# A change to a kernel

A Trainium2 kernel in Tile for eight cores. Each change is traced through the code before it is run; then its result is given, and at the end why.

## The inputs

From the reference program:

~~~python
kernel_name = 'mk_prb_d2_jaxref_r8_f4cc2d'
~~~

The reference program's inputs, by name, type and shape, before any split over the cores:

~~~text
L0_attn_hidden_states: bfloat16 [1, 1024, 512]
L0_attn_q_a_w: bfloat16 [512, 192]
L0_attn_q_a_norm_w: bfloat16 [192]
L0_attn_q_b_w: bfloat16 [192, 6144]
L0_attn_kv_a_w: bfloat16 [512, 128]
L0_attn_kv_a_norm_w: bfloat16 [64]
L0_attn_kv_b_w: bfloat16 [64, 8192]
L0_attn_o_w: bfloat16 [4096, 512]
L0_attn_idx_wq_w: bfloat16 [512, 2048]
L0_attn_idx_wk_w: bfloat16 [512, 128]
L0_attn_idx_weights_w: bfloat16 [512, 16]
L0_ffn_w1: bfloat16 [1376, 512]
L0_ffn_w3: bfloat16 [1376, 512]
L0_ffn_w2: bfloat16 [512, 1376]
L0_ffn_lora_A1: bfloat16 [16, 512]
L0_ffn_lora_B1: bfloat16 [1376, 16]
L0_ffn_lora_A3: bfloat16 [16, 512]
L0_ffn_lora_B3: bfloat16 [1376, 16]
L0_ffn_lora_A2: bfloat16 [16, 1376]
L0_ffn_lora_B2: bfloat16 [512, 16]
L1_attn_Wq: bfloat16 [512, 512]
L1_attn_Wkv: bfloat16 [512, 256]
L1_attn_Wo: bfloat16 [512, 512]
L1_attn_bo: bfloat16 [512]
L1_ffn_inter_w: bfloat16 [512, 2048]
L1_ffn_inter_b: bfloat16 [2048]
L1_ffn_output_w: bfloat16 [2048, 512]
L1_ffn_output_b: bfloat16 [512]
~~~

## The kernel

This version passes the check below. Parts that the changes do not touch are left out, as marked.

~~~python
from statistics import NormalDist
import ml_dtypes
import numpy as np
import concourse.bass as bass
from concourse import mybir
BF = mybir.dt.bfloat16
F32 = mybir.dt.float32
H16 = mybir.dt.float16
A = mybir.AluOpType
AF = mybir.ActivationFunctionType
AX = mybir.AxisListType
ALL = ("core_a", "core_b", "hbm")
RG = [list(range(8))]
NI = 5
WIN = 20.0
Q0 = [0, 16, 32, 48, 64, 64, 96, 96]
CH = [(0,), (1,), (2,), (3,), (4, 5), (6, 7)]
def input_shard_spec():
    return {
        "L0_attn_q_b_w": (None, ALL),
        "L0_attn_kv_b_w": (None, ALL),
        "L0_attn_o_w": (ALL, None),
        "L0_ffn_w1": (ALL, None),
        "L0_ffn_w3": (ALL, None),
        "L0_ffn_w2": (ALL, None),
        "L0_ffn_lora_B1": (ALL, None),
        "L0_ffn_lora_B3": (ALL, None),
        "L0_ffn_lora_B2": (ALL, None),
    }
def _tables():
    p = np.arange(128)
    bft = np.zeros((8, 128, 1024 + 16 + 128), np.float32)
    f32t = np.zeros((8, 128, 160), np.float32)
    nd = NormalDist()
    inv = 1.0 / 10000.0 ** (np.arange(0, 64, 2, dtype=np.float32) / 64)
    for c in range(8):
        pos = 128 * (p // 16) + 16 * c + p % 16
        k = np.arange(1024)
        bft[c, :, 0:1024] = np.where(k[None, :] <= pos[:, None], 0.0, -1e30)
        bft[c, :, 1024:1040] = (p[:, None] <= 16 * c + np.arange(16)[None, :]).astype(np.float32)
        ang = pos[:, None].astype(np.float32) * inv[None, :].astype(np.float32)
        cs, sn = np.cos(ang), np.sin(ang)
        tab = np.concatenate([cs, cs, -sn, sn], 1)
        bft[c, :, 1040:1168] = tab
        f32t[c, :, 0:128] = tab
        for i in range(128):
            n = float(max(pos[i] + 1, 129))
            z = nd.inv_cdf(1.0 - min(127.5 / n, 0.97))
            f32t[c, i, 128] = 1.0 / (128.0 * (i // 16 + 1))
            f32t[c, i, 129] = z
            f32t[c, i, 130] = 1.0 / (n * nd.pdf(z))
        f32t[c, :, 131:131 + NI + 1] = WIN * 2.0 ** -np.arange(0, NI + 1)
        f32t[c, :, 140:148] = np.arange(8)
    n8 = np.arange(128)
    mg = np.zeros((128, 16, 32), np.float32)
    for g in range(16):
        for q in range(32):
            mg[:, g, q] = (q == 8 * (g % 4) + n8 % 8)
    cb = np.concatenate([np.eye(128, dtype=np.float32), mg.reshape(128, 512)], 1)
    b16 = ml_dtypes.bfloat16
    return bft.astype(b16), f32t, cb.astype(b16)
def kernel(tc, ins, outs):
    nc = tc.nc
    PE, V, S, G, SY = nc.tensor, nc.vector, nc.scalar, nc.gpsimd, nc.sync
    out = outs[0]
    bft_np, f32t_np, cb_np = _tables()
    d_bft = nc.inline_tensor(bft_np, name="tab_bf")
    d_f32 = nc.inline_tensor(f32t_np, name="tab_f32")
    d_cb = nc.inline_tensor(cb_np, name="tab_c")
    def I(n):
        return ins[n][tuple(slice(None) for _ in ins[n].shape)]
    with tc.sbuf_pool(name="sb", bufs=1) as sb, tc.psum_pool(name="pS", bufs=2) as pS, tc.psum_pool(name="pA", bufs=4) as pA, tc.manual_schedule():
        TAGS = {"wiq": "big", "evo": "big", "wf2": "big", "ew13": "big2", "wf1": "big2", "eq0": "e8a", "wo1": "e8a", "eq1": "e8b", "wqP": "e8b",
                "QT": "e8c", "Wg": "wg", "mvo": "wg", "eO": "e8c", "qpe": "f4a", "eB": "f4a", "q1": "f4b", "KV1": "f4b", "q2": "f4c", "V1": "f4c", "iqT": "P2", "hT": "wp",
                "w13": "f4e", "OT": "f4e", "mw13": "f3a", "gl": "f3a", "lA2": "f3b", "gT": "f3b", "jf": "f4g", "QT1": "f4g", "ixs": "f4h", "O1T": "f4h", "O1": "w2", "mB": "ikrow", "O0": "f4g",
                "sl1": "w2", "mw2": "kb", "bi": "wo0", "bo2": "kb", "wkv1": "lA", "bft": "f5", "wq1": "f5", "ixb": "f2a", "x1": "f2a", "jb": "f2b", "mask": "f2b",
                "xn": "f1a", "x2": "f1a", "mq0": "f1b", "xn1": "f1b", "mq1": "f1c", "x1T": "f1c", "x1h": "mk", "maskT": "mk", "gx": "e8c"}
        def t(shape, dt, name, tag=None, bufs=None):
            kw = {}
            tag = tag or TAGS.get(name)
            if tag:
                kw["tag"] = tag
            if bufs:
                kw["bufs"] = bufs
            return sb.tile(shape, dt, name=name, **kw)
        def psA(name="psa"):
            return pA.tile([128, 512], F32, name=name, tag="a")
        def psS(name="pss"):
            return pS.tile([128, 2, 512], F32, name=name, tag="s")
        def cpy(e, o, i):
            if e is S:
                S.activation(o, i, AF.Copy)
            else:
                e.tensor_copy(o, i)
        pid = SY.partition_id()
        xo = t([128, 512], BF, "xo")
        xsrc = I("L0_attn_hidden_states")[0].rearrange("(m c t) d -> c m t d", m=8, c=8)
        SY.dma_start(out=xo[:], in_=xsrc[bass.ds(pid, 1)])
        cb = t([128, 640], BF, "cb")
        S.dma_start(out=cb[:], in_=d_cb[:, :])
        ident = cb[:, 0:128]
        wp = t([128, 4, 448], BF, "wp")
        wiw = t([128, 4, 16], BF, "wiw")
# ... lines 104 to 107 left out
        S.dma_start(out=wp[:, :, 128:256], in_=I("L0_attn_idx_wk_w").rearrange("(k p) n -> p k n", p=128))
        SY.dma_start(out=wp[:, :, 0:128], in_=I("L0_attn_kv_a_w").rearrange("(k p) n -> p k n", p=128))
        S.dma_start(out=wiw[:], in_=I("L0_attn_idx_weights_w").rearrange("(k p) n -> p k n", p=128))
        SY.dma_start(out=wp[:, :, 256:448], in_=I("L0_attn_q_a_w").rearrange("(k p) n -> p k n", p=128))
        f32t = t([128, 160], F32, "f32t")
        SY.dma_start(out=f32t[:], in_=d_f32[:, :, :][bass.ds(pid, 1)])
        wiq = t([128, 4, 2048], BF, "wiq")
        wiqs = I("L0_attn_idx_wq_w").rearrange("(k p) n -> p k n", p=128)
        for b in range(4):
            SY.dma_start(out=wiq[:, :, 512 * b:512 * b + 512], in_=wiqs[:, :, 512 * b:512 * b + 512])
        w13 = t([86, 2, 2, 512], BF, "w13")
        lA = t([16, 2, 512], BF, "lA")
        lB = t([86, 2, 2, 16], BF, "lB")
        for i, n in enumerate(["L0_ffn_w1", "L0_ffn_w3"]):
            SY.dma_start(out=w13[:, i], in_=I(n).rearrange("(a p) d -> p a d", p=86))
        lA2 = t([16, 1376], BF, "lA2")
        lB2 = t([64, 16], BF, "lB2")
        w2 = t([64, 1376], BF, "w2")
        SY.dma_start(out=w2[:], in_=I("L0_ffn_w2"))
        qb0 = t([128, 768], BF, "qb0")
        qb1 = t([64, 768], BF, "qb1")
# ... lines 129 to 132 left out
        G.dma_start(out=qb0[:], in_=I("L0_attn_q_b_w")[0:128, :])
        G.dma_start(out=qb1[:], in_=I("L0_attn_q_b_w")[128:192, :])
        G.dma_start(out=kb[:], in_=I("L0_attn_kv_b_w"))
        G.dma_start(out=nq0[:], in_=I("L0_attn_q_a_norm_w")[0:128].unsqueeze(1))
        G.dma_start(out=nq1[:], in_=I("L0_attn_q_a_norm_w")[128:192].unsqueeze(1))
        G.dma_start(out=nkv[:], in_=I("L0_attn_kv_a_norm_w").unsqueeze(1))
# ... lines 139 to 141 left out
        G.dma_start(out=lA2[:], in_=I("L0_ffn_lora_A2"))
        G.dma_start(out=lB2[:], in_=I("L0_ffn_lora_B2"))
        bft = t([128, 1168], BF, "bft")
        SY.dma_start(out=bft[:], in_=d_bft[:, :, :][bass.ds(pid, 1)])
        cbias = bft[:, 0:1024]
        wo0 = t([128, 4, 512], BF, "wo0")
        SY.dma_start(out=wo0[:], in_=I("L0_attn_o_w").rearrange("(h p) n -> p h n", p=128))
        ones = t([128, 128], BF, "ones")
        G.memset(ones[:], 1.0)
        cap = t([128, 1], F32, "cap")
        G.memset(cap[:], 3e38)
        G.memset(cap[0:16, :], -1e29)
        zero16 = t([128, 272], BF, "zero16")
        G.memset(zero16[:], 0.0)
# ... lines 156 to 158 left out
        G.tensor_copy(wie[:].rearrange("p k n e -> p (k n) e"), wiw[:].rearrange("p k n -> p (k n)").unsqueeze(2).broadcast_to([128, 64, 8]))
        def allgather(dst, src, stream):
            with tc.collective(replica_groups=RG, shared_outs=[dst], sems=1, stream=stream) as cc:
                (rs,) = cc.sems
                inc = cc.remote_dma_broadcast_einops(dst, src, remote_sem=rs, repeat="R p f -> S p R f")
                cc.wait_inc(rs, inc, acquire=[dst])
        def ln_stats(x, tag):
            st = t([128, 6], F32, "st" + tag)
            mv = t([128, 2], F32, "mv" + tag)
            r = t([128, 2], F32, "r" + tag)
            V.bn_stats(st[:], x)
            V.bn_aggr(mv[:], st[:])
            S.activation(r[:, 0:1], mv[:, 1:2], AF.Sqrt, bias=eps[:])
            V.reciprocal(r[:, 1:2], r[:, 0:1])
            return mv[:, 0:1], r[:, 1:2]
        def rms(x, n, tag):
            j = t([128, n], BF, "rj" + tag)
            r = t([128, 3], F32, "rr" + tag)
            S.activation(j[:], x, AF.Square, accum_out=r[:, 0:1])
            S.activation(r[:, 1:2], r[:, 0:1], AF.Sqrt, scale=1.0 / n, bias=eps[:])
            V.reciprocal(r[:, 2:3], r[:, 1:2])
            return r[:, 2:3]
        def transpose4(src, dst, e=V):
            ps = psA()
            for k in range(4):
                PE.matmul(ps[:, 128 * k:128 * k + 128], lhsT=src[:, 128 * k:128 * k + 128], rhs=ident, start=True, stop=True)
            cpy(e, dst[:].rearrange("p k q -> p (k q)"), ps[:])
# ... lines 186 to 190 left out
        def heat(n):
            pw = psS("pw")
            for i in range(n):
                PE.matmul(pw[:, 0, 0:272], lhsT=zero16[:, 0:128], rhs=zero16[:], start=True, stop=True)
        def heatA(n):
            pw = psA("pw")
            for i in range(n):
                PE.matmul(pw[:, 0:272], lhsT=zero16[:, 0:128], rhs=zero16[:], start=True, stop=True)
# ... lines 199 to 234 left out
        def iq_head(hq):
            ps = psA()
            for hh in range(4):
                h = 4 * hq + hh
                for k in range(4):
                    for i, xx in enumerate((xnT, xlT)):
                        PE.matmul(ps[:, 128 * hh:128 * hh + 128], lhsT=wiq[:, k, 128 * h:128 * h + 128], rhs=xx[:, k, :], start=k + i == 0, stop=k + i == 4)
            return ps
        def iq_evac(hq, ps):
            pv = ps[:].rearrange("p (h g e) -> p g h e", h=4, e=8)
            hs = slice(4 * hq, 4 * hq + 4)
            S.activation(iqT[:, 0, :, hs, :], pv, AF.Copy)
            V.tensor_tensor(iqT[:, 1, :, hs, :], pv, iqT[:, 0, :, hs, :], A.subtract)
        p0 = iq_head(0)
        ps = psA()
# ... lines 250 to 257 left out
        ps = psA()
# ... lines 259 to 266 left out
        ps = psA()
# ... lines 268 to 283 left out
        ps = psA()
# ... lines 285 to 288 left out
        for src, dst in ((qb0, mq0), (qb1, mq1)):
# ... lines 290 to 303 left out
        ps = psA()
# ... lines 305 to 312 left out
        KTL = t([128, 8, 128], H16, "KTL")
        KTP = t([128, 8, 128], H16, "KTP")
# ... lines 315 to 323 left out
        RB = [t([128, 4, 1024], F32, "RB%d" % i, tag="P%d" % i) for i in range(2)]
        slot = [0]
        def score(g, eng):
# ... lines 327 to 336 left out
            R = RB[(slot[0] // 4) % 2][:, slot[0] % 4, 0:n]
# ... lines 338 to 344 left out
        def wsum(batch):
            for b in range(2):
                for g, R in batch:
                    gb = g // 4
                    nn = min(512, 128 * (g // 2 + 1) - 512 * b)
                    if nn <= 0:
                        continue
                    PE.matmul(ix[b][32 * gb:32 * gb + 32, 0:nn], lhsT=Wg[:, g, :], rhs=R[:, 512 * b:512 * b + nn], start=False, stop=False, tile_position=(0, 32 * gb), skip_group_check=True)
# ... lines 353 to 355 left out
        def lora_t():
            ps = psA()
            for i in range(2):
                for a in range(2):
                    PE.matmul(ps[0:16, 172 * i + 86 * a:172 * i + 86 * a + 86], lhsT=lB[:, i, a, :], rhs=ident[0:86, 0:86], start=True, stop=True)
            PE.matmul(ps[0:16, 344:408], lhsT=lB2[:], rhs=ident[0:64, 0:64], start=True, stop=True)
            S.activation(lBT[:].rearrange("p a b -> p (a b)"), ps[0:16, 0:344], AF.Copy, scale=2.0)
            S.activation(lB2T[:], ps[0:16, 344:408], AF.Copy, scale=2.0)
        def w13_piece(i, kp):
            ps = psA()
            for kk in range(2):
                k = 2 * kp + kk
                o = 172 * kk
                ks = slice(128 * k, 128 * k + 128)
                PE.matmul(ps[:, o:o + 172], lhsT=lA[:, i, ks], rhs=lBT[:, i, :], start=True, stop=False, skip_group_check=True)
                for a in range(2):
                    PE.matmul(ps[:, o + 86 * a:o + 86 * a + 86], lhsT=w13[:, i, a, ks], rhs=ident[0:86, 0:86], start=False, stop=True, skip_group_check=True)
            cpy(V if kp else S, mw13[:, i, 2 * kp:2 * kp + 2, :].rearrange("p k o -> p (k o)"), ps[:, 0:344])
        mw2 = t([128, 11, 64], H16, "mw2")
        S.activation(mw2[:, 10, :], ident[:, 0:64], AF.Copy, scale=0.0)
        def w2_piece(c):
            a0, a1 = ((0, 8), (8, 11))[c]
            ps = psA()
            for a in range(a0, a1):
                n = min(128, 1376 - 128 * a)
                o = ps[0:n, 64 * (a - a0):64 * (a - a0) + 64]
                PE.matmul(o, lhsT=lA2[:, 128 * a:128 * a + n], rhs=lB2T[:], start=True, stop=False, skip_group_check=True)
                PE.matmul(o, lhsT=w2[:, 128 * a:128 * a + n], rhs=ident[0:64, 0:64], start=False, stop=True, skip_group_check=True)
            if c == 0:
                S.activation(mw2[:, 0:8, :].rearrange("p a b -> p (a b)"), ps[:], AF.Copy)
            else:
                S.activation(mw2[:, 8:10, :].rearrange("p a b -> p (a b)"), ps[:, 0:128], AF.Copy)
                S.activation(mw2[0:96, 10, :], ps[0:96, 128:192], AF.Copy)
        ew13 = t([128, 8, 2, 4, 172], H16, "ew13")
        ew2 = t([128, 8, 11, 64], H16, "ew2")
        def w13_ag():
            allgather(ew13[:].rearrange("p r a b c -> p r (a b c)"), mw13[:].rearrange("p a b c -> p (a b c)"), "W13")
            allgather(ew2[:].rearrange("p r a b -> p r (a b)"), mw2[:].rearrange("p a b -> p (a b)"), "W2")
        C2b = bft[:, 1040:1104]
        S2b = bft[:, 1104:1168]
# ... lines 396 to 398 left out
        def qpe_mm():
            for c in range(4):
                ps = psA()
                o3 = ps[:].rearrange("p (r b) -> p r b", r=2)
                PE.matmul(o3, lhsT=qlT0[:], rhs=eq0[:, 2 * c:2 * c + 2, 1, :], start=True, stop=False)
                PE.matmul(o3, lhsT=qlT1[:], rhs=eq1[:, 2 * c:2 * c + 2, 1, :], start=False, stop=True)
                S.activation(qpe[:, 8 * c:8 * c + 8, :].rearrange("p h d -> p (h d)"), ps[:], AF.Copy)
        def rope():
            for c in range(2):
                hs = slice(16 * c, 16 * c + 16)
                V.tensor_tensor(q1[:, hs], qpe[:, hs], C2b.unsqueeze(1).broadcast_to([128, 16, 64]), A.mult)
                V.tensor_tensor(q2[:, hs, 0:32], qpe[:, hs, 32:64], S2b[:, 0:32].unsqueeze(1).broadcast_to([128, 16, 32]), A.mult)
                V.tensor_tensor(q2[:, hs, 32:64], qpe[:, hs, 0:32], S2b[:, 32:64].unsqueeze(1).broadcast_to([128, 16, 32]), A.mult)
                V.tensor_tensor(q1[:, hs], q1[:, hs], q2[:, hs], A.add)
        QT = t([128, 2, 16, 128], H16, "QT")
        def qt(hg, e=S):
            psl = psA("psl")
            psp = psA("psp")
            for p_ in range(4):
                c, o = 2 * hg + p_ // 2, 128 * (p_ % 2)
                sl = slice(128 * p_, 128 * p_ + 128)
                PE.matmul(psl[:, sl], lhsT=eq0[:, c, 0, o:o + 128], rhs=qlT0[:], start=True, stop=False)
                PE.matmul(psl[:, sl], lhsT=eq1[:, c, 0, o:o + 128], rhs=qlT1[:], start=False, stop=True)
                h = 8 * hg + 2 * p_
                PE.matmul(psp[:, sl], lhsT=q1[:, h:h + 2, :].rearrange("p h d -> p (h d)"), rhs=ident, start=True, stop=True)
            for i_, p_ in enumerate((psl, psp)):
                cpy(e, QT[:, i_, 4 * hg:4 * hg + 4, :].rearrange("p h q -> p (h q)"), p_[:])
        Vt = t([128, 8, 65], H16, "Vt")
        batches = [[15, 11, 7, 3], [14, 10, 6, 2], [13, 9, 5, 1], [12, 8, 4, 0]]
        pieces = {(0, 0): lora_t, (0, 2): lambda: w13_piece(0, 0), (0, 3): lambda: w13_piece(0, 1), (1, 2): lambda: w13_piece(1, 0),
                  (1, 3): lambda: w13_piece(1, 1), (2, 2): lambda: w2_piece(0), (2, 3): lambda: w2_piece(1)}
        prev = None
        for bi_, gs_ in enumerate(batches):
            cur = []
            for gi, g in enumerate(gs_):
                cur.append((g, score(g, (V, S, V, S)[gi] if bi_ % 2 else (S, V, S, V)[gi])))
                if gi == 1 and prev:
                    wsum(prev)
# ... lines 437 to 443 left out
                w13_ag()
        ps = psA()
        for j in range(8):
            PE.matmul(ps[:, 64 * j:64 * j + 64], lhsT=KTL[0:64, j, :], rhs=ident[0:64, 0:64], start=True, stop=True)
        S.activation(Vt[:, :, 0:64], ps[:].rearrange("p (j c) -> p j c", j=8), AF.Copy)
        G.memset(Vt[:, :, 64:65], 1.0)
        wsum(prev)
        x = t([128, 1024], F32, "ixs")
        xb = t([128, 1024], BF, "ixb")
        jb = t([128, 1024], BF, "jb")
        jf = t([128, 1024], F32, "jf")
        sm = t([128, 32], F32, "sm")
        for b in range(2):
            hb = slice(512 * b, 512 * b + 512)
            S.activation(jf[:, hb], ix[b][:], AF.Copy, accum_out=sm[:, b:b + 1])
            V.tensor_tensor(xb[:, hb], ix[b][:], cbias[:, hb], A.add)
        for b in range(2):
            hb = slice(512 * b, 512 * b + 512)
            S.activation(jf[:, hb], ix[b][:], AF.Square, accum_out=sm[:, 2 + b:3 + b])
            V.tensor_tensor(x[:, hb], ix[b][:], cbias[:, hb], A.add)
        def topk():
            V.tensor_tensor(sm[:, 4:6], sm[:, 0:4:2], sm[:, 1:4:2], A.add)
            V.tensor_scalar(sm[:, 4:6], sm[:, 4:6], f32t[:, 128:129], None, A.mult)
            V.scalar_tensor_tensor(sm[:, 6:7], sm[:, 4:5], sm[:, 4:5], sm[:, 5:6], A.mult, A.subtract)
            S.activation(sm[:, 7:8], sm[:, 6:7], AF.Sqrt, scale=-1.0, bias=eps[:])
            tt = t([128, 1], F32, "tt")
            V.scalar_tensor_tensor(tt[:], sm[:, 7:8], f32t[:, 129:130], sm[:, 4:5], A.mult, A.add)
            D = t([128, NI + 1], F32, "Dt")
            V.tensor_scalar(jb[:], xb[:], tt[:], 0.0, A.is_ge, A.add, accum_out=sm[:, 8:9])
            V.tensor_tensor(sm[:, 9:10], sm[:, 7:8], f32t[:, 130:131], A.mult)
            V.tensor_scalar(D[:], f32t[:, 131:131 + NI + 1], sm[:, 9:10], None, A.mult)
            V.tensor_scalar(sm[:, 8:9], sm[:, 8:9], -127.5, sm[:, 9:10], A.add, A.mult)
            V.tensor_tensor(tt[:], tt[:], sm[:, 8:9], A.add)
            for i in range(NI):
                V.tensor_scalar(jb[:], xb[:], tt[:], 0.0, A.is_ge, A.add, accum_out=sm[:, 5:6])
                V.tensor_scalar(sm[:, 6:7], sm[:, 5:6], 127.5, 0.5, A.is_ge, A.subtract)
                V.scalar_tensor_tensor(tt[:], D[:, i:i + 1], sm[:, 6:7], tt[:], A.mult, A.add)
            V.scalar_tensor_tensor(sm[:, 7:8], D[:, NI:NI + 1], 1.05, tt[:], A.mult, A.add)
            V.tensor_scalar(jb[:], xb[:], sm[:, 7:8], 0.0, A.is_ge, A.add, accum_out=sm[:, 8:9])
            V.scalar_tensor_tensor(jf[:], jb[:], -2e30, x[:], A.mult, A.add)
            V.max(sm[:, 16:24], jf[:])
            V.tensor_scalar(sm[:, 9:10], sm[:, 8:9], -1.0, 127.0, A.mult, A.add)
            V.scalar_tensor_tensor(sm[:, 24:32], f32t[:, 140:148], sm[:, 9:10], sm[:, 16:24], A.is_equal, A.mult, accum_out=sm[:, 10:11])
            V.tensor_scalar(sm[:, 11:12], sm[:, 10:11], cap[:], -1e29, A.min, A.max)
            mask = t([128, 1024], BF, "mask")
            V.tensor_scalar(mask[:], x[:], sm[:, 11:12], None, A.is_ge)
            return mask
        PT3 = [t([128, 2, 8, 4, 128], BF, "PT%d" % i, tag="P%d" % i) for i in range(3)]
        for i in (2, 0, 1):
            for j in range(1, 8):
                G.memset(PT3[i][:, :, j, :, 0:16 * j], 0.0)
        PH = [PT3[2], PT3[0], PT3[1], PT3[2]]
        qt(0)
        mask = topk()
        heat(14)
        def spack(ps, js):
            if len(js) == 1:
                w = 128 - Q0[js[0]]
                return [[ps[:, u, 0:4 * w].rearrange("p (h q) -> p h q", h=4) for u in range(2)]]
            w = 128 - Q0[js[0]]
            return [[ps[:, u, 4 * ji * w:4 * (ji + 1) * w].rearrange("p (h q) -> p h q", h=4) for u in range(2)] for ji in range(2)]
        def expall(P, ci, ps, scale):
            js = CH[ci]
            w = 128 - Q0[js[0]]
            if len(js) == 1:
                S.activation(P[:, :, js[0], :, Q0[js[0]]:128], ps[:, :, 0:4 * w].rearrange("p u (h q) -> p u h q", h=4), AF.Exp, scale=scale)
            else:
                S.activation(P[:, :, js[0]:js[0] + 2, :, Q0[js[0]]:128].rearrange("p u j h q -> p u (j h) q"),
                             ps[:, :, 0:8 * w].rearrange("p u (x q) -> p u x q", q=w), AF.Exp, scale=scale)
        def s0(hg, ci):
            ps = psS()
            pk = spack(ps, CH[ci])
            for ji, j in enumerate(CH[ci]):
                for i_, kk in enumerate((KTL, KTP)):
                    for u in range(2):
                        us = slice(64 * u, 64 * u + 64)
                        PE.matmul(pk[ji][u], lhsT=kk[us, j, :], rhs=QT[us, i_, 4 * hg:4 * hg + 4, Q0[j]:128], start=i_ == 0, stop=i_ == 1, tile_position=(64 * u, 0))
            expall(PH[hg], ci, ps, 192.0 ** -0.5)
        gl = t([128, 1376], H16, "gl")
        sl1 = t([128, 2, 344], F32, "sl1", tag="w2")
        def ffn0(c):
            p1 = psA("p1")
            p3 = psA("p3")
            for i, p_ in enumerate((p1, p3)):
                for k in range(4):
                    PE.matmul(p_[:, 0:344].rearrange("p (r o) -> p r o", r=2), lhsT=xnT[:, k, :], rhs=ew13[:, 2 * c:2 * c + 2, i, k, :], start=k == 0, stop=k == 3)
            cs = slice(344 * c, 344 * c + 344)
            S.activation(sl1[:, c % 2], p1[:, 0:344], AF.Tanh, scale=0.5)
            V.scalar_tensor_tensor(sl1[:, c % 2], sl1[:, c % 2], 1.0, p1[:, 0:344], A.add, A.mult)
            V.scalar_tensor_tensor(gl[:, cs], sl1[:, c % 2], 0.5, p3[:, 0:344], A.mult, A.mult)
        gT = t([128, 11, 128], H16, "gT")
        def gtr(c):
            a0, a1 = ((0, 4), (4, 8), (8, 11))[c]
            ps = psA()
            for a in range(a0, a1):
                n = min(128, 1376 - 128 * a)
                PE.matmul(ps[0:n, 128 * (a - a0):128 * (a - a0) + 128], lhsT=gl[:, 128 * a:128 * a + n], rhs=ident, start=True, stop=True)
            if c < 2:
                S.activation(gT[:, a0:a1, :].rearrange("p a b -> p (a b)"), ps[:], AF.Copy)
            else:
                S.activation(gT[:, 8:10, :].rearrange("p a b -> p (a b)"), ps[:, 0:256], AF.Copy)
                S.activation(gT[0:96, 10, :], ps[0:96, 256:384], AF.Copy)
        evo = t([128, 8, 2, 512], H16, "evo")
        def prep_vo():
            mvo = t([128, 2, 512], H16, "mvo")
            for pr in range(2):
                ps = psA()
                for hh in range(2):
                    PE.matmul(ps[64 * hh:64 * hh + 64, :], lhsT=kbT[:, 2 * pr + hh, 1, :], rhs=wo0[:, 2 * pr + hh, :], start=True, stop=True, tile_position=(0, 64 * hh))
                S.activation(mvo[:, pr, :], ps[:], AF.Copy)
            allgather(evo[:].rearrange("p r a b -> p r (a b)"), mvo[:].rearrange("p a b -> p (a b)"), "VO")
        for ci in range(6):
# ... lines 556 to 569 left out
        for b in range(2):
            ps = psA()
            for jj in range(4):
                j = 4 * b + jj
                PE.matmul(ps[:, 128 * jj:128 * jj + 128], lhsT=mask[:, 128 * j:128 * j + 128], rhs=ident, start=True, stop=True)
            cpy(V, maskT[:, 4 * b:4 * b + 4, :].rearrange("p j q -> p (j q)"), ps[:])
        def maskmul(hg):
            for j in range(8):
                e = G if j in (3, 6, 7) else V
                pv = PH[hg][:, :, j, :, Q0[j]:128]
                q_ = Q0[j]
                mv_ = maskT[:, j, q_:128].unsqueeze(1).unsqueeze(1).broadcast_to([128, 2, 4, 128 - q_])
                e.tensor_tensor(pv, pv, mv_, A.mult)
        O0 = t([128, 32, 64], H16, "O0")
        OT = t([128, 16, 128], H16, "OT")
        den = t([128, 2, 32], F32, "den")
        def pv0(hu):
            hg, u = hu // 2, hu % 2
            po = psA("po")
            for hh in range(4):
                for j in range(8):
                    PE.matmul(po[:, 65 * hh:65 * hh + 65], lhsT=PH[hg][:, u, j, hh], rhs=Vt[:, j, :], start=j == 0, stop=j == 7, skip_group_check=True)
            return po
        def norm0(hu, po):
            po3 = po[:, 0:260].rearrange("p (h c) -> p h c", h=4)
            h4 = slice(8 * (hu // 2) + hu % 2, 8 * (hu // 2) + 8, 2)
            V.reciprocal(den[:, 0, h4], po3[:, :, 64])
            V.tensor_tensor(O0[:, h4, :], po3[:, :, 0:64], den[:, 0, h4].unsqueeze(2).broadcast_to([128, 4, 64]), A.mult)
        def ot0(hg):
            ps = psA()
            for a in range(4):
                PE.matmul(ps[:, 128 * a:128 * a + 128], lhsT=O0[:, 8 * hg + 2 * a:8 * hg + 2 * a + 2, :].rearrange("p h c -> p (h c)"), rhs=ident, start=True, stop=True)
            S.activation(OT[:, 4 * hg:4 * hg + 4, :].rearrange("p a q -> p (a q)"), ps[:], AF.Copy)
        s0(2, 0)
        s0(2, 1)
        maskmul(0)
        s0(2, 2)
        ffn0(1)
        s0(2, 3)
        s0(2, 4)
        s0(2, 5)
        pa = pv0(0)
        pb = pv0(1)
        maskmul(1)
        s0(3, 0)
        s0(3, 1)
        norm0(0, pa)
        norm0(1, pb)
        maskmul(2)
        ffn0(2)
        s0(3, 2)
        s0(3, 3)
        pa = pv0(2)
        pb = pv0(3)
        ot0(0)
        norm0(2, pa)
        norm0(3, pb)
        s0(3, 4)
        s0(3, 5)
        ffn0(3)
        maskmul(3)
        pa = pv0(4)
        pb = pv0(5)
        ot0(1)
        norm0(4, pa)
        norm0(5, pb)
        gtr(0)
        gtr(1)
        gtr(2)
        y0 = psA("y0")
        def evo_mm(a0, a1, first, last):
            for a in range(a0, a1):
                PE.matmul(y0[:], lhsT=OT[:, a, :], rhs=evo[:, a // 2, a % 2, :], start=first and a == a0, stop=last and a == a1 - 1)
        evo_mm(0, 8, True, False)
        pa = pv0(6)
        pb = pv0(7)
        ot0(2)
        norm0(6, pa)
        norm0(7, pb)
        for a in range(11):
            n = min(128, 1376 - 128 * a)
            PE.matmul(y0[:].rearrange("p (r o) -> p r o", r=8), lhsT=gT[0:n, a, :], rhs=ew2[0:n, :, a, :], start=False, stop=False)
        ot0(3)
        evo_mm(8, 12, False, False)
        evo_mm(12, 16, False, True)
        heat(12)
        S.activation(dum[:], eps[:], AF.Sqrt)
        x1 = t([128, 512], F32, "x1")
        V.tensor_tensor(x1[:], y0[:], xo[:], A.add)
        wkv1 = t([128, 4, 256], BF, "wkv1")
        SY.dma_start(out=wkv1[:], in_=I("L1_attn_Wkv").rearrange("(k p) n -> p k n", p=128))
        wq1 = t([128, 4, 512], BF, "wq1")
        SY.dma_start(out=wq1[:], in_=I("L1_attn_Wq").rearrange("(k p) n -> p k n", p=128))
        bi = t([4, 4, 128], BF, "bi")
        SY.dma_start(out=bi[:], in_=I("L1_ffn_inter_b").rearrange("(c f n) -> f c n", f=4, n=128))
        bo2 = t([1, 2, 512], BF, "bo2")
        SY.dma_start(out=bo2[:, 0, :], in_=I("L1_attn_bo").unsqueeze(0))
        SY.dma_start(out=bo2[:, 1, :], in_=I("L1_ffn_output_b").unsqueeze(0))
        wo1 = t([128, 4, 512], BF, "wo1")
        SY.dma_start(out=wo1[:], in_=I("L1_attn_Wo").rearrange("(k p) n -> p k n", p=128))
        wf1 = t([128, 4, 2048], BF, "wf1")
        SY.dma_start(out=wf1[:], in_=I("L1_ffn_inter_w").rearrange("(k p) n -> p k n", p=128))
        wf2 = t([128, 16, 512], BF, "wf2")
        SY.dma_start(out=wf2[:], in_=I("L1_ffn_output_w").rearrange("(k p) n -> p k n", p=128))
        wqP = t([128, 4, 8, 4, 32], BF, "wqP")
        G.memset(wqP[:].rearrange("p a b c d -> p (a b c d)"), 0.0)
        for k in range(4):
            for a in range(2):
                G.tensor_copy(wqP[:, k, 4 * a:4 * a + 4, :, 0:16],
                              wq1[:, k, 256 * a:256 * a + 256].rearrange("p (g r d) -> p r g d", g=4, r=4))
        G.tensor_scalar(bi[:], bi[:], 0.5, None, A.mult)
        V1 = t([128, 8, 8, 17], H16, "V1")
        G.memset(V1[:, :, :, 16:17], 1.0)
        mu1, rstd1 = ln_stats(x1[:], "1")
        xn1 = t([128, 512], H16, "xn1")
        V.tensor_scalar(xn1[:], x1[:], mu1, rstd1, A.subtract, A.mult)
        x1T = t([128, 4, 128], H16, "x1T")
        x1h = t([128, 4, 128], H16, "x1h")
        ps = psA()
        for k in range(4):
            PE.matmul(ps[:, 128 * k:128 * k + 128], lhsT=xn1[:, 128 * k:128 * k + 128], rhs=ident, start=True, stop=True)
        V.tensor_copy(x1T[:].rearrange("p k q -> p (k q)"), ps[:])
        heat(5)
        S.activation(x1h[:].rearrange("p k q -> p (k q)"), ps[:], AF.Copy, scale=0.5)
        S.activation(dum[:], eps[:], AF.Exp)
        ps = psA()
        for a in range(2):
            for k in range(4):
                PE.matmul(ps[:, 128 * a:128 * a + 128], lhsT=wkv1[:, k, 128 * a:128 * a + 128], rhs=x1T[:, k, :], start=k == 0, stop=k == 3)
        mB = t([128, 256], H16, "mB")
        V.tensor_copy(mB[:], ps[:, 0:256])
        eB = t([128, 8, 256], H16, "eB")
        allgather(eB[:], mB[:], "B")
        QT1 = t([128, 8, 128], H16, "QT1")
        for a in range(2):
            ps = psA()
            for r in range(4):
                for k in range(4):
                    PE.matmul(ps[:, 128 * r:128 * r + 128], lhsT=wqP[:, k, 4 * a + r].rearrange("p g d -> p (g d)"), rhs=x1T[:, k, :], start=k == 0, stop=k == 3)
            V.tensor_copy(QT1[:, 4 * a:4 * a + 4, :].rearrange("p a b -> p (a b)"), ps[:])
        hT = t([128, 16, 128], H16, "hT")
        gx = t([128, 2, 512], F32, "gx")
        gv, gs = gx[:, 0, :], gx[:, 1, :]
        fps = [None]
        def ffn1(F):
            c, f = F // 4, F % 4
            if f == 0:
                fps[0] = psA()
                PE.matmul(fps[0][:].rearrange("p (f q) -> p f q", f=4), lhsT=bi[:, c, :], rhs=ident[0:4, 0:4].unsqueeze(2).broadcast_to([4, 4, 128]), start=True, stop=False, skip_group_check=True)
            ps = fps[0]
            for k in range(4):
                PE.matmul(ps[:, 128 * f:128 * f + 128], lhsT=wf1[:, k, 128 * F:128 * F + 128], rhs=x1h[:, k, :], start=False, stop=k == 3, skip_group_check=True)
            return ps
        def gelu_a(ps):
            S.activation(gs, ps[:], AF.Square)
            V.scalar_tensor_tensor(gv, gs, 1.0 / (4 * 0.044715), ps[:], A.add, A.mult)
        def gelu_t():
            S.activation(gs, gv, AF.Tanh, scale=8 * 0.044715 * (2.0 / np.pi) ** 0.5)
        def gelu_b(c, ps):
            V.scalar_tensor_tensor(hT[:, 4 * c:4 * c + 4, :].rearrange("p a b -> p (a b)"), gs, 1.0, ps[:], A.add, A.mult)
        for F in range(4):
            ps = ffn1(F)
# ... lines 732 to 736 left out
        heat(6)
        KV1 = t([128, 2, 8, 128], H16, "KV1")
        for a in range(2):
            V.tensor_copy(KV1[:, a].rearrange("p j (r t) -> p j r t", t=16), eB[:, :, 128 * a:128 * a + 128].rearrange("p r (j t) -> p j r t", t=16))
        gelu_b(0, ps)
        gelu_a(pu)
        U = [PT3[0], PT3[1], PT3[2], PT3[0]]
        def s1(i, ci):
            a, pr = i // 2, i % 2
            ps = psS()
            pk = spack(ps, CH[ci])
            for ji, j in enumerate(CH[ci]):
                for u in range(2):
                    g = 2 * pr + u
                    gs = slice(32 * g, 32 * g + 16)
                    PE.matmul(pk[ji][u], lhsT=KV1[gs, a, j, :], rhs=QT1[gs, 4 * a:4 * a + 4, Q0[j]:128], start=True, stop=True, tile_position=(32 * g, 0))
            expall(U[i], ci, ps, 0.25)
            for j in CH[ci]:
# ... lines 755 to 757 left out
        def v1(a):
            for b in range(2):
                ps = psA()
                for jj in range(4):
                    PE.matmul(ps[:, 128 * jj:128 * jj + 128], lhsT=KV1[:, a, 4 * b + jj, :], rhs=ident, start=True, stop=True)
                V.tensor_copy(V1[:, 4 * b:4 * b + 4, 4 * a:4 * a + 4, 0:16], ps[:].rearrange("p (j g d) -> p j g d", j=4, g=4)[:, :, :, 16:32])
        O1 = t([128, 512], H16, "O1")
        O1T = t([128, 4, 128], H16, "O1T")
        def pv1(i, h8s):
            a, pr = i // 2, i % 2
            for h8 in h8s:
                hh = 8 * pr + h8
                for j in range(8):
                    PE.matmul(pos[a][:, 17 * hh:17 * hh + 17], lhsT=U[i][:, h8 // 4, j, h8 % 4], rhs=V1[:, j, 4 * a + hh // 4, :], start=j == 0 and a == 0, stop=j == 7, skip_group_check=True)
        def norm1(a, po):
            po3 = po[:, 0:272].rearrange("p (h c) -> p h c", h=16)
            h16 = slice(16 * a, 16 * a + 16)
            V.reciprocal(den[:, 1, h16], po3[:, :, 16])
            V.tensor_tensor(O1[:, 256 * a:256 * a + 256].rearrange("p (h c) -> p h c", h=16), po3[:, :, 0:16], den[:, 1, h16].unsqueeze(2).broadcast_to([128, 16, 16]), A.mult)
        y1 = psA("y1")
        pos = [None, None]
        def ffn2(f):
            PE.matmul(y1[:], lhsT=hT[:, f, :], rhs=wf2[:, f, :], start=False, stop=False)
        for i in range(2):
            PE.matmul(y1[:], lhsT=ones[0:1, :], rhs=bo2[:, i, :], start=i == 0, stop=False)
        def heat1(n):
            for _ in range(n):
                PE.matmul(y1[:, 0:272], lhsT=zero16[:, 0:128], rhs=zero16[:], start=False, stop=False)
        for ci in range(6):
            s1(0, ci)
# ... lines 788 to 793 left out
                gelu_b(2, ps)
            if ci in (1, 2):
                v1(ci - 1)
            if ci > 1:
                ffn1(4 + 2 * ci)
                ps = ffn1(5 + 2 * ci)
                if ci % 2:
                    gelu_a(ps)
        pos[0] = psA("poa")
        for i in range(1, 3):
            for ci in range(6):
                s1(i, ci)
                if i == 1 and ci == 0:
                    gelu_t()
                    gelu_b(3, ps)
                for f in range(8 * ci // 6, 8 * (ci + 1) // 6):
                    ffn2(8 * (i - 1) + f)
                heat1(1 if i == 2 or ci > 3 else 3)
                pv1(i - 1, range(8 * ci // 6, 8 * (ci + 1) // 6))
        norm1(0, pos[0])
        pos[1] = psA("pob")
        PE.matmul(pos[1][:, 0:272], lhsT=ident, rhs=zero16[:], start=True, stop=False, skip_group_check=True)
        def pvj(ci):
            for j in CH[ci]:
                for h8 in range(8):
                    hh = 8 + h8
                    PE.matmul(pos[1][:, 17 * hh:17 * hh + 17], lhsT=U[3][:, h8 // 4, j, h8 % 4], rhs=V1[:, j, 4 + hh // 4, :], start=False, stop=j == 7, skip_group_check=True)
        ps = psA()
        for ci in range(6):
            s1(3, ci)
            heat1(3)
            pv1(2, range(8 * ci // 6, 8 * (ci + 1) // 6))
            if ci == 1:
                for k in range(2):
                    PE.matmul(ps[:, 128 * k:128 * k + 128], lhsT=O1[:, 128 * k:128 * k + 128], rhs=ident, start=True, stop=True)
                V.tensor_copy(O1T[:, 0:2].rearrange("p k q -> p (k q)"), ps[:, 0:256])
            if ci == 3:
                for r in range(2):
                    PE.matmul(y1[:], lhsT=O1T[:, r, :], rhs=wo1[:, r, :], start=False, stop=False)
            if ci > 1:
                pvj(ci - 2)
        heat1(2)
        pvj(4)
        pvj(5)
        norm1(1, pos[1])
        ps = psA()
        for k in range(2, 4):
            PE.matmul(ps[:, 128 * k:128 * k + 128], lhsT=O1[:, 128 * k:128 * k + 128], rhs=ident, start=True, stop=True)
        V.tensor_copy(O1T[:, 2:4].rearrange("p k q -> p (k q)"), ps[:, 256:512])
        for r in range(2, 4):
            PE.matmul(y1[:], lhsT=O1T[:, r, :], rhs=wo1[:, r, :], start=False, stop=r == 3)
        x2 = t([128, 512], BF, "x2")
        V.tensor_tensor(x2[:], y1[:], x1[:], A.add)
        eO = t([128, 8, 512], BF, "eO")
        allgather(eO[:], x2[:], "O")
        osrc = out[0].rearrange("(m c t) d -> m t c d", m=8, c=8)
        for m in range(8):
            (SY if m % 2 else S).dma_start(out=osrc[m], in_=eO[16 * m:16 * m + 16, :, :])
~~~

## The check

Each version is built for the chip and then run in the instruction-level simulator with its race detector on. The run must end, and the outputs must be finite and agree with the reference within bounds. A version can fail by a data race, a semaphore race, a deadlock, NaN or inf, wrong values, a read of memory that it has not written, or a refusal by the build. The simulator fills memory that was never written with NaN and refuses most reads of bytes that still belong to an earlier tile. Tile gives a tile its slot at its first write; tiles of one tag take their slots in the order in which the code first writes them, while other ready work may be reordered; a deadlock over slots is found when the kernel is built. The race detector takes semaphore waits and drains, with what follows from them, as order. Queue order serves between TensorE's matmuls and transposes, except in the row-tile case below; on another engine it does not order a compute instruction's write after an earlier compute instruction's read, whatever the distance. It also counts as data races, when nothing orders them, two engines on one PSUM bank and 32-partition quadrant, reads included; two matmuls from different row tiles of one tiling mode into one bank and quadrant; and two Pool instructions in which different Q7 cores both read or both write the same 16 partitions, the cores being counted from each operand's start partition. A wait on an engine's compute instruction covers its earlier compute instructions. Most reads of SBUF or PSUM bytes last written under another tensor's name are refused, padding included.

## Change 1, to the kernel above

~~~diff
--- before.py
+++ after.py
@@ -51,6 +51,7 @@
             f32t[c, i, 130] = 1.0 / (n * nd.pdf(z))
         f32t[c, :, 131:131 + NI + 1] = WIN * 2.0 ** -np.arange(0, NI + 1)
         f32t[c, :, 140:148] = np.arange(8)
+        f32t[c, :, 148] = np.minimum(pos + 1, 128)
     n8 = np.arange(128)
     mg = np.zeros((128, 16, 32), np.float32)
     for g in range(16):
@@ -486,7 +487,7 @@
             V.scalar_tensor_tensor(sm[:, 24:32], f32t[:, 140:148], sm[:, 9:10], sm[:, 16:24], A.is_equal, A.mult, accum_out=sm[:, 10:11])
             V.tensor_scalar(sm[:, 11:12], sm[:, 10:11], cap[:], -1e29, A.min, A.max)
             mask = t([128, 1024], BF, "mask")
-            V.tensor_scalar(mask[:], x[:], sm[:, 11:12], None, A.is_ge)
+            V.tensor_scalar(mask[:], x[:], sm[:, 11:12], 0.0, A.is_ge, A.add, accum_out=sm[:, 12:13])
             return mask
         PT3 = [t([128, 2, 8, 4, 128], BF, "PT%d" % i, tag="P%d" % i) for i in range(3)]
         for i in (2, 0, 1):
@@ -496,6 +497,43 @@
         qt(0)
         mask = topk()
         heat(14)
+        okt = t([128, 40], F32, "okt")
+        ok1 = t([128, 1], BF, "ok1")
+        bad = t([1, 2], mybir.dt.int32, "bad")
+        def guard(layer):
+            dn = den[:, layer, :]
+            V.tensor_scalar(okt[:, 0:32], dn, 1e-30, None, A.is_ge)
+            V.scalar_tensor_tensor(okt[:, 0:32], dn, 1e30, okt[:, 0:32], A.is_le, A.mult, accum_out=okt[:, 32:33])
+            if layer == 0:
+                V.tensor_tensor(okt[:, 33:34], sm[:, 12:13], f32t[:, 148:149], A.is_equal)
+                V.scalar_tensor_tensor(ok1[:], okt[:, 32:33], 31.5, okt[:, 33:34], A.is_ge, A.mult)
+            else:
+                V.tensor_scalar(ok1[:], okt[:, 32:33], 31.5, None, A.is_ge)
+            pg = psA("pg")
+            PE.matmul(pg[0:1, 0:1], lhsT=ok1[:], rhs=ones[:, 0:1], start=True, stop=True)
+            V.tensor_scalar(bad[:, layer:layer + 1], pg[0:1, 0:1], 127.5, None, A.is_lt)
+            return nc.values_load(bad[0:1, layer:layer + 1], min_val=0, max_val=1)
+        def slow_views(P):
+            M = P[:].rearrange("p u j h q -> p (u j h q)")
+            return (M[:, 0:2048].bitcast(F32), M[:, 2048:4096].bitcast(F32), M[:, 4096:6144].bitcast(F32),
+                    M[:, 6144:7168].bitcast(H16), M[:, 7168:8192].bitcast(H16))
+        def slow_head(scores, bias, Sx, E, ET, vals, nv, scale, dst):
+            ps = psS("psx")
+            scores(ps)
+            V.tensor_tensor(Sx, ps[:].rearrange("p a b -> p (a b)"), bias, A.add)
+            V.tensor_reduce(sm[:, 24:25], Sx, axis=AX.X, op=A.max)
+            V.tensor_scalar(sm[:, 25:26], sm[:, 24:25], -scale, None, A.mult)
+            S.activation(E, Sx, AF.Exp, scale=scale, bias=sm[:, 25:26])
+            for b in range(2):
+                pt = psA("ptx")
+                for jj in range(4):
+                    PE.matmul(pt[:, 128 * jj:128 * jj + 128], lhsT=E[:, 512 * b + 128 * jj:512 * b + 128 * jj + 128], rhs=ident, start=True, stop=True)
+                V.tensor_copy(ET[:, 512 * b:512 * b + 512], pt[:])
+            po = psA("pox")
+            for j in range(8):
+                PE.matmul(po[:, 0:nv + 1], lhsT=ET[:, 128 * j:128 * j + 128], rhs=vals(j), start=j == 0, stop=j == 7)
+            V.reciprocal(sm[:, 26:27], po[:, nv:nv + 1])
+            V.tensor_scalar(dst, po[:, 0:nv], sm[:, 26:27], None, A.mult)
         def spack(ps, js):
             if len(js) == 1:
                 w = 128 - Q0[js[0]]
@@ -649,9 +687,38 @@
         for a in range(11):
             n = min(128, 1376 - 128 * a)
             PE.matmul(y0[:].rearrange("p (r o) -> p r o", r=8), lhsT=gT[0:n, a, :], rhs=ew2[0:n, :, a, :], start=False, stop=False)
+        bad0 = guard(0)
         ot0(3)
         evo_mm(8, 12, False, False)
         evo_mm(12, 16, False, True)
+        with tc.If(bad0 > 0):
+            W, Mb, Sx, E, ET = slow_views(PT3[0])
+            V.tensor_copy(W, x[:])
+            for r in range(16):
+                V.max(sm[:, 16:24], W)
+                V.match_replace(W, sm[:, 16:24], W, -3e38)
+            V.tensor_scalar(W, W, -2e38, None, A.is_le)
+            V.scalar_tensor_tensor(W, x[:], -1e29, W, A.is_ge, A.mult)
+            V.tensor_scalar(Mb, W, 1e30, -1e30, A.mult, A.add)
+            O0v = O0[:].rearrange("p (a two) c -> p a two c", two=2)
+            qsl = W.bitcast(H16)[:, 0:256].rearrange("p (i q) -> p i q", i=2)
+            with tc.For_i(0, 16, 1) as pr_:
+                V.tensor_copy(qsl, QT[:, :, bass.ds(pr_, 1), :].rearrange("p i o q -> p i (o q)"))
+                for u in range(2):
+                    us = slice(64 * u, 64 * u + 64)
+                    def sc0(ps):
+                        for b in range(2):
+                            for i_, kk in enumerate((KTL, KTP)):
+                                PE.matmul(ps[:, b, :], lhsT=qsl[us, i_, :], rhs=kk[us, 4 * b:4 * b + 4, :], start=i_ == 0, stop=i_ == 1, tile_position=(64 * u, 0))
+                    slow_head(sc0, Mb, Sx, E, ET, lambda j: Vt[:, j, :], 64, 192.0 ** -0.5, O0v[:, bass.ds(pr_, 1), u, :].rearrange("p o c -> p (o c)"))
+            for hg in range(4):
+                ot0(hg)
+            evo_mm(0, 16, True, False)
+            for a in range(11):
+                n = min(128, 1376 - 128 * a)
+                PE.matmul(y0[:].rearrange("p (r o) -> p r o", r=8), lhsT=gT[0:n, a, :], rhs=ew2[0:n, :, a, :], start=False, stop=a == 10)
+            for j in range(1, 8):
+                G.memset(PT3[0][:, :, j, :, 0:16 * j], 0.0)
         heat(12)
         S.activation(dum[:], eps[:], AF.Sqrt)
         x1 = t([128, 512], F32, "x1")
@@ -836,12 +903,35 @@
         pvj(4)
         pvj(5)
         norm1(1, pos[1])
+        bad1 = guard(1)
         ps = psA()
         for k in range(2, 4):
             PE.matmul(ps[:, 128 * k:128 * k + 128], lhsT=O1[:, 128 * k:128 * k + 128], rhs=ident, start=True, stop=True)
         V.tensor_copy(O1T[:, 2:4].rearrange("p k q -> p (k q)"), ps[:, 256:512])
         for r in range(2, 4):
             PE.matmul(y1[:], lhsT=O1T[:, r, :], rhs=wo1[:, r, :], start=False, stop=r == 3)
+        with tc.If(bad1 > 0):
+            W, Mb, Sx, E, ET = slow_views(PT3[1])
+            SY.dma_start(out=W.bitcast(BF)[:, 0:1024], in_=d_bft[:, :, 0:1024][bass.ds(pid, 1)])
+            cb1 = W.bitcast(BF)[:, 0:1024]
+            O1v = O1[:].rearrange("p (a g r d) -> p a g r d", a=2, g=4, r=4)
+            qs1 = Mb.bitcast(H16)[:, 0:128]
+            for a in range(2):
+                with tc.For_i(0, 4, 1) as rr:
+                    V.tensor_copy(qs1, QT1[:, bass.ds(rr + 4 * a, 1), :].rearrange("p o q -> p (o q)"))
+                    for g in range(4):
+                        gs_ = slice(32 * g, 32 * g + 16)
+                        def sc1(ps):
+                            for b in range(2):
+                                PE.matmul(ps[:, b, :], lhsT=qs1[gs_, :], rhs=KV1[gs_, a, 4 * b:4 * b + 4, :], start=True, stop=True, tile_position=(32 * g, 0))
+                        slow_head(sc1, cb1, Sx, E, ET, lambda j: V1[:, j, 4 * a + g, :], 16, 0.25, O1v[:, a, g, bass.ds(rr, 1), :].rearrange("p o d -> p (o d)"))
+            transpose4(O1, O1T)
+            for i in range(2):
+                PE.matmul(y1[:], lhsT=ones[0:1, :], rhs=bo2[:, i, :], start=i == 0, stop=False)
+            for f in range(16):
+                ffn2(f)
+            for r in range(4):
+                PE.matmul(y1[:], lhsT=O1T[:, r, :], rhs=wo1[:, r, :], start=False, stop=r == 3)
         x2 = t([128, 512], BF, "x2")
         V.tensor_tensor(x2[:], y1[:], x1[:], A.add)
         eO = t([128, 8, 512], BF, "eO")
~~~

### Trace

1. Diff, hunk by hunk.
- `f32t[c, :, 148]`: one more column in a 160-wide table.
- The `mask` line gains op1 `A.add` and `accum_out=sm[:, 12:13]`.
- New tiles `okt`, `ok1`, `bad`; `guard` (one "a" bank, one register load); `slow_views` over a PT tile; `slow_head` (one "s" tile, three "a" tiles).
- `guard(0)` follows the FFN matmuls. `tc.If(bad0 > 0)` rewrites PT3[0], O0, OT, y0 and parts of `sm`.
- `guard(1)` follows `norm1(1, ...)`. `tc.If(bad1 > 0)` rewrites PT3[1], O1, O1T, y1 and parts of `sm`.

2. Table. Columns 0-127, 128-130, 131-136 and 140-147 were in use, so 148 is free. For p < 16, `pos = 16c + p` is at most 127 and the entry is pos+1. From p = 16 on it is 128. `cap[0:16]` is -1e29, so those rows keep all their causal keys, pos+1 of them. The expected counts agree with the selection. A tie or a missed threshold merely takes the exact branch.

3. Mask count. Does the extra op spoil the mask? `x >= thr` is 0 or 1, and the accumulator goes to fp32 `sm`, in the form already used by `V.tensor_scalar(jb[:], xb[:], tt[:], 0.0, A.is_ge, A.add, accum_out=sm[:, 8:9])`. A sum up to 1024 is exact. `slow_head` later uses sm columns 24-26 and the selection 16-23; column 12 is left alone until `guard(0)` reads it.

4. guard(0). Is all of `den[:, 0, :]` written? `norm0(hu)` writes `8*(hu//2)+hu%2`, step 2, four heads. hu=0 gives 0,2,4,6; hu=1 gives 1,3,5,7; hu=7 gives 25,27,29,31. All 32 precede the call. `okt[:, 32:33]` sums 32 ones, against 31.5. `ok1` is fully written, and the matmul over 128 partitions yields at most 128, against 127.5. `pg[0:1, 0:1]` is read by VectorE, which may read PSUM. `bad` is int32 in SBUF, each column written before its load.

5. guard(1). `norm1(0)` fills 0-15 and `norm1(1)` fills 16-31 of `den[:, 1]`. The else branch writes `ok1` again, and Tile orders this after the first matmul's read. This closes.

6. PSUM slots. pA has four banks. In If 0, y0 holds one; `ptx`, `ptx`, `pox` need three, and each is released by a VectorE copy or multiply. Before it, pa, pb, the `ot0(2)` bank and pg follow y0: pg takes the bank freed by `norm0(6, pa)`, which precedes it. In If 1, y1 holds one, while pos[0], pos[1] and the `ps` of the first O1T half have had their last reads. No cycle forms.

7. Views. PT3 has 2*8*4*128 = 8192 two-byte elements per partition. W, Mb and Sx take 2048 each, 1024 fp32; E and ET take 1024 each, ending at 8192. They are disjoint and belong to the same tile name.

8. Selection. `x` (tag f4h) is shared with `O1T`, first written in layer 1, so `x` is still live. Sixteen rounds of `V.max` and `match_replace` remove 128 values, marking them -3e38. `W <= -2e38` marks them and `x >= -1e29` drops the noncausal ones. Mb is 0 or -1e30. For a short row the -1e30 duplicates are consumed but dropped.

9. Layer-0 loop. pr_=0 handles heads 0 and 1, pr_=7 heads 14 and 15, pr_=15 heads 30 and 31. The fast path stores QT index 4hg+h with half u as head 8hg+2h+u, the same as `O0v[:, pr_, u]`. qsl overlays W, dead once Mb exists. `lhsT=qsl[us]` and `kk[us]` share start partition 64u. Each `ps[:, b, :]` is 512 fp32, one bank, both written before VectorE reads them.

10. Could row tiles u=0 and u=1 meet in one bank? Each `psx` holds one u only. A slot returns only after `V.tensor_tensor(Sx, ps[:]...)` has read it, and Tile puts the wait in. That is the order the Trainium skill's PSUM page asks for between row tiles, where software must synchronise. The four values of g in layer 1 are handled the same way.

11. Softmax. The bias is -scale*max, so E is at most 1 and fits fp16; the sum is at least 1 through the ones column of `Vt` (65 wide, written at column 64 by the memset) or `V1` (17 wide). Each row has at least one causal key, so there is no NaN. E is transposed with `ident` in a 16-bit mix, into fp32 PSUM.

12. Recomputing y0. `evo_mm(0, 16, True, False)` starts afresh over all 512 columns, so the old sum is dropped, and the eleven gT matmuls restore the FFN. OT, evo, gT and ew2 are all alive: wf2, which takes evo's slot, is written later. QT's tag e8c passes to gx only later.

13. PT3[0] becomes U[0] in layer 1. Are its zeros lost? The block ends with `G.memset(PT3[0][:, :, j, :, 0:16 * j], 0.0)` for j=1..7, which rewrites the triangle; exp covers the rest. The memsets start at partition 0, so each Q7 core keeps its own partitions. PT3[1] is not read after If 1.

14. Layer 1. bft's slot has gone to wq1, hence the reload: the DMA writes `W.bitcast(BF)[:, 0:1024]` from the DRAM table under PT's name. `qs1` lies in Mb, which is otherwise unused. For a=1, rr=3 the index is 7, the last of QT1. Head 4g+r reads `V1[:, j, 4a+g]`, as `4 * a + hh // 4` does.

15. Recomputing y1. The bias matmul with `start=i == 0` clears and overwrites; 16 `ffn2`, then four O1T/wo1 matmuls complete it. The zero heat terms are not needed. hT, wf2, bo2 and wo1 have no later tenant, and eO takes e8c, which this block does not read.

16. Names. The blocks use `gs_`, so the `gs` that gelu closes over survives; `x` is not rebound in the printed lines.

17. Control flow. The gathers lie outside both Ifs, so cores that branch differently still issue the same collectives. The loops' barriers are local to a core. How the builder treats these blocks inside `manual_schedule` is unseen. `score` is partly left out and its text is untouched.

18. Forecast: no fault is met in the printed lines. The riskiest new access is the reuse of PT3[0] as scratch before layer 1, closed by the ending memset loop. The remaining doubt is the builder's treatment of If and For_i here. A pass is expected.

Verdict before the run: it passes the check (chance of passing: 73 in 100).

### Result

The version deadlocked.

~~~text
concourse.bass_interp.DeadlockException: Deadlock detected!
Tile ptx_1664 (needed by I-1642, BassTileLoopBlock from kernel.py::705) is waiting for a slot of tag 'a' of pool 'pA' (bufs=4); only 1 of that tag's slots is held (by y0_1474), but this control-flow block can't start until as many are free as its body uses.
If the tiles on a line above must be live at the same time, raise bufs= for their tag or give some of them another tag.
Core 0, ins I-1720, InstMatmult from kernel.py::639 deadlocked waiting for instruction I-1686, InstTensorScalarPtr from kernel.py::536 to complete in instruction I-1720
Core 0, ins I-1720, InstMatmult from kernel.py::639 deadlocked waiting for instruction I-1718, InstTensorScalarPtr from kernel.py::536 to complete in instruction I-1720
Core 0, ins I-1720, InstMatmult from kernel.py::639 deadlocked waiting for instruction I-1709, InstMatmult from kernel.py::534 to start in instruction I-1720
Core 0, ins I-1720, InstMatmult from kernel.py::639 deadlocked waiting for instruction I-1642, BassTileLoopBlock from kernel.py::705 to start in instruction I-1720
Core 0, ins I-1721, InstMatmult from kernel.py::639 deadlocked waiting for instruction I-1720, InstMatmult from kernel.py::639 to start in instruction I-1721
Core 0, ins I-1721, InstMatmult from kernel.py::639 deadlocked waiting for instruction I-1709, InstMatmult from kernel.py::534 to start in instruction I-1721
Core 0, ins I-1722, InstMatmult from kernel.py::639 deadlocked wait
~~~

## Trying a fix

The message says ptx_1664, needed by the loop block at kernel.py::705 (`with tc.For_i(0, 16, 1) as pr_:`), lacks a slot of tag 'a': y0_1474 holds one of four, and the block starts only when as many are free as its body uses. Each `slow_head` makes two `ptx` and one `pox`, and `for u in range(2)` calls it twice: six tiles against three free slots. y0 must survive until x1, so the block never starts; the `ot0` matmuls (639) wait behind it. The printed message is cut. Step 6 counted one head's three as enough. Layer 1 has twelve such tiles per body while y1 lives. A repair can keep loop scratch off the slots beside y0 and y1. Tag 's' holds no live tile here, so two 's' tiles per body serve; the exact branch's four `ot0` tiles move there too.

~~~diff
--- before.py
+++ after.py
@@ -518,6 +518,5 @@
             return (M[:, 0:2048].bitcast(F32), M[:, 2048:4096].bitcast(F32), M[:, 4096:6144].bitcast(F32),
                     M[:, 6144:7168].bitcast(H16), M[:, 7168:8192].bitcast(H16))
-        def slow_head(scores, bias, Sx, E, ET, vals, nv, scale, dst):
-            ps = psS("psx")
+        def slow_head(ps, pt, scores, bias, Sx, E, ET, vals, nv, scale, dst):
             scores(ps)
             V.tensor_tensor(Sx, ps[:].rearrange("p a b -> p (a b)"), bias, A.add)
@@ -526,13 +525,11 @@
             S.activation(E, Sx, AF.Exp, scale=scale, bias=sm[:, 25:26])
             for b in range(2):
-                pt = psA("ptx")
                 for jj in range(4):
-                    PE.matmul(pt[:, 128 * jj:128 * jj + 128], lhsT=E[:, 512 * b + 128 * jj:512 * b + 128 * jj + 128], rhs=ident, start=True, stop=True)
-                V.tensor_copy(ET[:, 512 * b:512 * b + 512], pt[:])
-            po = psA("pox")
+                    PE.matmul(pt[:, b, 128 * jj:128 * jj + 128], lhsT=E[:, 512 * b + 128 * jj:512 * b + 128 * jj + 128], rhs=ident, start=True, stop=True)
+                V.tensor_copy(ET[:, 512 * b:512 * b + 512], pt[:, b, :])
             for j in range(8):
-                PE.matmul(po[:, 0:nv + 1], lhsT=ET[:, 128 * j:128 * j + 128], rhs=vals(j), start=j == 0, stop=j == 7)
-            V.reciprocal(sm[:, 26:27], po[:, nv:nv + 1])
-            V.tensor_scalar(dst, po[:, 0:nv], sm[:, 26:27], None, A.mult)
+                PE.matmul(pt[:, 0, 0:nv + 1], lhsT=ET[:, 128 * j:128 * j + 128], rhs=vals(j), start=j == 0, stop=j == 7)
+            V.reciprocal(sm[:, 26:27], pt[:, 0, nv:nv + 1])
+            V.tensor_scalar(dst, pt[:, 0, 0:nv], sm[:, 26:27], None, A.mult)
         def spack(ps, js):
             if len(js) == 1:
@@ -704,4 +701,6 @@
             qsl = W.bitcast(H16)[:, 0:256].rearrange("p (i q) -> p i q", i=2)
             with tc.For_i(0, 16, 1) as pr_:
+                px0 = psS("psx")
+                pt0 = psS("ptx")
                 V.tensor_copy(qsl, QT[:, :, bass.ds(pr_, 1), :].rearrange("p i o q -> p i (o q)"))
                 for u in range(2):
@@ -711,7 +710,10 @@
                             for i_, kk in enumerate((KTL, KTP)):
                                 PE.matmul(ps[:, b, :], lhsT=qsl[us, i_, :], rhs=kk[us, 4 * b:4 * b + 4, :], start=i_ == 0, stop=i_ == 1, tile_position=(64 * u, 0))
-                    slow_head(sc0, Mb, Sx, E, ET, lambda j: Vt[:, j, :], 64, 192.0 ** -0.5, O0v[:, bass.ds(pr_, 1), u, :].rearrange("p o c -> p (o c)"))
+                    slow_head(px0, pt0, sc0, Mb, Sx, E, ET, lambda j: Vt[:, j, :], 64, 192.0 ** -0.5, O0v[:, bass.ds(pr_, 1), u, :].rearrange("p o c -> p (o c)"))
+            pto = psS("pto")
             for hg in range(4):
-                ot0(hg)
+                for a in range(4):
+                    PE.matmul(pto[:, hg % 2, 128 * a:128 * a + 128], lhsT=O0[:, 8 * hg + 2 * a:8 * hg + 2 * a + 2, :].rearrange("p h c -> p (h c)"), rhs=ident, start=True, stop=True)
+                S.activation(OT[:, 4 * hg:4 * hg + 4, :].rearrange("p a q -> p (a q)"), pto[:, hg % 2, :], AF.Copy)
             evo_mm(0, 16, True, False)
             for a in range(11):
@@ -919,4 +921,6 @@
             for a in range(2):
                 with tc.For_i(0, 4, 1) as rr:
+                    px1 = psS("psx")
+                    pt1 = psS("ptx")
                     V.tensor_copy(qs1, QT1[:, bass.ds(rr + 4 * a, 1), :].rearrange("p o q -> p (o q)"))
                     for g in range(4):
@@ -925,5 +929,5 @@
                             for b in range(2):
                                 PE.matmul(ps[:, b, :], lhsT=qs1[gs_, :], rhs=KV1[gs_, a, 4 * b:4 * b + 4, :], start=True, stop=True, tile_position=(32 * g, 0))
-                        slow_head(sc1, cb1, Sx, E, ET, lambda j: V1[:, j, 4 * a + g, :], 16, 0.25, O1v[:, a, g, bass.ds(rr, 1), :].rearrange("p o d -> p (o d)"))
+                        slow_head(px1, pt1, sc1, cb1, Sx, E, ET, lambda j: V1[:, j, 4 * a + g, :], 16, 0.25, O1v[:, a, g, bass.ds(rr, 1), :].rearrange("p o d -> p (o d)"))
             transpose4(O1, O1T)
             for i in range(2):
~~~

Each loop body now uses two 's' tiles and no 'a' tile, so it can start while y0 or y1 holds a bank; the layer-1 branch keeps a single 'a' tile, in `transpose4`. Scores of the next row tile reuse a bank only after VectorE has read it, and the value product reuses bank 0 after its copy, both ordered by Tile. The risks are a fault the deadlock hid in the branches and the builder's slot count over a whole If. Chance of passing: 62 in 100.

The patched version passed the check.

The run confirms that the loops start once their bodies use two 's' tiles and no 'a' tile; the patched version was not run on a chip. It cures the fault and keeps both exact branches. The heads of one body share a score tile and a `ptx` tile, so each waits for the readers of the one before. Moving all loop scratch off tag 'a' is stricter than the message asks: by its count a body with at most three 'a' tiles should fit beside `y0` (not run). Moving the four `ot0` tiles was not tested alone, so its need is unproven. The printed result does not show whether the inputs took either exact branch, so the pass shows that the branches build, not that their values are right.

## Why change 1 failed

The rule that decides is the builder's, given in the message: a control-flow block starts only when its body's slots are free together. Releases inside the body do not lower that demand, which here was at least four, since three free slots were too few. The patched layer-1 If names four 's' tiles over its two loops against `bufs=2` and builds, so an If's demand is not a plain count of the names in it.

Before the change no such block stood here: straight-line code takes one slot at a time, and the four banks were enough beside `y0`.

On a chip. The build stops while the instructions are being ordered, so no program exists and nothing reaches a chip.

The trace in hindsight. Step 6 went wrong: "In If 0, y0 holds one; `ptx`, `ptx`, `pox` need three, and each is released by a VectorE copy or multiply." It counted one call where the body makes two, and left the branch's four `ot0` tiles out. It then assumed that slots recycled inside the block count as free, as they do in straight-line code, and ended "No cycle forms".

The printed code showed `bufs=4`, `y0` allocated before the If and used after the loop, and two calls in a loop body that is scheduled as one unit. Step 6 treated If 1 just as briefly, with `y1` held, so the same refusal was likely there (not run).

Step 17 put the doubt on how the builder treats the blocks inside `manual_schedule`; the slot demand of the loop body was the thing to count. The addressing and arithmetic of steps 8, 9, 13 and 14 recount correctly.

To carry over. When a change puts pool tiles into a Tile `For_i` or `If`, count every tile of a tag that the unrolled body names and compare that with the slots left free by tiles that live across the block and that its body does not use. At a count of `bufs` or more, expect the block to need every slot. Recycling inside the body does not lower the demand.
